# A change to a kernel

A Trainium2 kernel in Tile for eight cores. Each change is traced through the code before it is run; then its result is given, and at the end why.

## The inputs

From the reference program:

~~~python
kernel_name = 'mk_conv_seq_d2_conv_nchw512_3912d8'
~~~

The reference program's inputs, by name, type and shape, before any split over the cores:

~~~text
x: bfloat16 [8, 512, 32, 32]
L0_conv_Wq: bfloat16 [512, 512]
L0_conv_bq: bfloat16 [512]
L0_conv_Wk: bfloat16 [512, 512]
L0_conv_bk: bfloat16 [512]
L0_conv_Wv: bfloat16 [512, 512]
L0_conv_bv: bfloat16 [512]
L0_conv_Wo: bfloat16 [512, 512]
L0_conv_bo: bfloat16 [512]
L0_conv_Wsp: bfloat16 [8, 512]
L0_conv_bsp: bfloat16 [8]
L0_conv_Wse1: bfloat16 [32, 512]
L0_conv_bse1: bfloat16 [32]
L0_conv_Wse2: bfloat16 [512, 32]
L0_conv_bse2: bfloat16 [512]
L0_conv_gamma: bfloat16 [512]
L0_conv_beta: bfloat16 [512]
L1_conv_PE: bfloat16 [32, 32, 32]
L1_conv_Wq: bfloat16 [256, 512]
L1_conv_bq: bfloat16 [256]
L1_conv_Wk: bfloat16 [256, 512]
L1_conv_bk: bfloat16 [256]
L1_conv_Wv: bfloat16 [512, 512]
L1_conv_bv: bfloat16 [512]
L1_conv_W1: bfloat16 [512, 512]
L1_conv_b1: bfloat16 [512]
L1_conv_W2: bfloat16 [512, 512]
L1_conv_b2: bfloat16 [512]
~~~

## The kernel

This version passes the check below.

~~~python
import math
from contextlib import ExitStack
import ml_dtypes
import numpy as np
from concourse import bass, mybir
from concourse.libnrt import PhysicalAddress, get_dma_mask_from_physical, logical_to_physical_core_id
BF = mybir.dt.bfloat16
F32 = mybir.dt.float32
AF = mybir.ActivationFunctionType
OP = mybir.AluOpType
AX = mybir.AxisListType
NT = 8
CT = 4
H = 8
def input_shard_spec():
    return {"x": (("core_a", "core_b", "hbm"), None, None, None)}
def _pool_tables():
    n = np.arange(1024)
    r, c = n // 32, n % 32
    pm = np.zeros((1024, 49), np.float32)
    up = np.zeros((49, 1024), np.float32)
    for i in range(7):
        r0, r1 = math.floor(i * 32 / 7), math.ceil((i + 1) * 32 / 7)
        for j in range(7):
            c0, c1 = math.floor(j * 32 / 7), math.ceil((j + 1) * 32 / 7)
            pm[(r >= r0) & (r < r1) & (c >= c0) & (c < c1), i * 7 + j] = 1.0
    cell = (r * 7 // 32) * 7 + (c * 7 // 32)
    up[cell, n] = 1.0
    return pm, up
SCALE0 = 0.125
SCALE1 = 1.0 / math.sqrt(32.0)
def send_piece(tc, cc, sem, dst_ap, src_ap, first, stores):
    for arm in tc.SwitchCoreId([mybir.EngineType.Pool, mybir.EngineType.SP], n=256):
        rank = arm.logical % 8
        if rank == 0:
            if first:
                cc.wait_entry_barrier(synchronizes=dst_ap(None))
            inc = 0
            for r in range(1, 8):
                src = logical_to_physical_core_id(arm.logical + r, arm.node_id_4, trn_type="TRN2")
                inc += bin(get_dma_mask_from_physical(src, arm.pa.phys)).count("1")
            cc.wait_inc(sem, inc, acquire=dst_ap(None))
            stores()
        else:
            dst = logical_to_physical_core_id(arm.logical - rank, arm.node_id_4, trn_type="TRN2")
            pa = PhysicalAddress.from_phys(dst, node_id=arm.node_id_4)
            cc.remote_dma(dst_ap(rank), src_ap, remote_sem=sem, pid=pa.pnc, routing_id=pa.rid,
                          dma_engine_mask=get_dma_mask_from_physical(arm.pa.phys, dst))
def kernel(tc, ins, outs):
    nc = tc.nc
    out = outs[0]
    pm_np, up_np = _pool_tables()
    pm_d = nc.inline_tensor(np.ascontiguousarray(pm_np.reshape(8, 128, 49).transpose(1, 0, 2)), name="pm_tab")
    up_d = nc.inline_tensor(up_np.astype(ml_dtypes.bfloat16), name="up_tab")
    id_d = nc.inline_tensor(np.eye(128).astype(ml_dtypes.bfloat16), name="id_tab")
    hm_np = np.zeros((128, 2), np.float32)
    for i in range(2):
        hm_np[(np.arange(128) % 64) // 32 == i, i] = 1.0
    hmask_d = nc.inline_tensor(hm_np, name="hmask_tab")
    def mm(*a, **k):
        return tc.keep_in_program_order(nc.tensor.matmul(*a, **k))
    def pin(inst, on=True):
        return tc.keep_in_program_order(inst) if on else inst
    def trn(*a):
        return tc.keep_in_program_order(nc.tensor.transpose(*a))
    with ExitStack() as es:
        cp = es.enter_context(tc.sbuf_pool(name="const", bufs=1))
        ep = es.enter_context(tc.sbuf_pool(name="epool", bufs=14))
        sp = es.enter_context(tc.sbuf_pool(name="small", bufs=2))
        ps_av = es.enter_context(tc.psum_pool(name="ps_av", bufs=1))
        ps0 = ExitStack()
        ps_s = ps0.enter_context(tc.psum_pool(name="ps_s0", bufs=2))
        ps_pj = ps0.enter_context(tc.psum_pool(name="ps_pj", bufs=2))
        def slot(dt=F32):
            return ps_s.tile([128, 2, 512] if dt == F32 else [128, 4, 512], dt, tag="s", name="s")
        bsrc = ["pj"]
        flip = [0]
        def bank(dt=F32):
            shape = [128, 1, 512] if dt == F32 else [128, 2, 512]
            if bsrc[0] == "pj":
                return ps_pj.tile(shape, dt, tag="pj", name="pj")
            if bsrc[0] == "av":
                flip[0] ^= 1
                return ps_av.tile(shape, dt, tag=f"av{flip[0]}", name="pj")
            return slot(dt)
        def accs():
            return [ps_av.tile([128, 512], F32, tag=f"av{j}", name=f"av{j}") for j in range(2)]
        xs = cp.tile([128, CT, 1024], BF, name="xs", tag="tx")
        xin = ins["x"].rearrange("b (t p) h w -> p (b t) (h w)", p=128)
        for t in range(CT):
            (nc.sync if t % 2 == 0 else nc.scalar).dma_start(out=xs[:, t, :], in_=xin[:, t, :])
        wse1 = cp.tile([32, 512], BF, name="wse1")
        nc.sync.dma_start(out=wse1[:], in_=ins["L0_conv_Wse1"][:, :])
        ident = cp.tile([128, 128], BF, name="ident")
        nc.scalar.dma_start(out=ident[:], in_=id_d[:, :])
        wse2 = cp.tile([128, CT, 32], BF, name="wse2")
        nc.scalar.dma_start(out=wse2[:], in_=ins["L0_conv_Wse2"].rearrange("(t p) j -> p t j", p=128))
        wT = {}
        for nm in ["L0_conv_Wq", "L0_conv_Wk", "L0_conv_Wv", "L0_conv_Wo", "L1_conv_Wq", "L1_conv_Wk",
                   "L1_conv_Wv", "L1_conv_W1", "L1_conv_W2"]:
            ro = ins[nm].shape[0]
            w = cp.tile([128, CT, ro], BF, name="wT_" + nm, tag="tw_" + nm)
            nc.sync.dma_start_transpose(out=w[:, :, :], in_=ins[nm][:, :])
            wT[nm] = w
        col = {}
        vcols = {}
        def load_vecs(tag, vecs):
            n = sum(k for _, k in vecs)
            vrow = cp.tile([n, 128], BF, name="vrow" + tag)
            o = 0
            for name, k in vecs:
                if k == 2:
                    for c in range(2):
                        for d in range(2):
                            nc.gpsimd.dma_start(out=vrow[o:o + 2, d * 64 + c * 32:d * 64 + c * 32 + 32],
                                                in_=ins[name].rearrange("(k c d e) -> c d k e", k=2, c=2, d=2)[c, d])
                else:
                    nc.gpsimd.dma_start(out=vrow[o:o + k, :], in_=ins[name].rearrange("(k p) -> k p", p=128))
                col[name] = (tag, o)
                o += k
            return vrow
        def turn_vecs(tag, vrow):
            n = vrow.shape[0]
            p = bank(BF)
            trn(p[:, 0, 0:n], vrow[:, :], ident[0:n, 0:n])
            vcols[tag] = cp.tile([128, n], F32, name="vcol" + tag)
            nc.vector.tensor_copy(vcols[tag][:], p[:, 0, 0:n])
        def vc(name, t, k=1):
            tag, o = col[name]
            return vcols[tag][:, o + t:o + t + k]
        def vcd(name, t):
            tag, o = col[name]
            return vcols[tag][:, bass.ds(t + o, 1)]
        vrow_a = load_vecs("a", [("L0_conv_bse2", 4), ("L0_conv_bq", 4), ("L0_conv_bk", 4)])
        bse1 = cp.tile([32, 1], BF, name="bse1")
        nc.gpsimd.dma_start(out=bse1[:], in_=ins["L0_conv_bse1"].rearrange("(p f) -> p f", f=1))
        wsp = cp.tile([8, 512], BF, name="wsp")
        nc.gpsimd.dma_start(out=wsp[:], in_=ins["L0_conv_Wsp"][:, :])
        rows = cp.tile([1, 512 * 2 + 8], BF, name="rows")
        nc.gpsimd.dma_start(out=rows[:, 1024:1032], in_=ins["L0_conv_bsp"].rearrange("(o f) -> o f", o=1))
        pm = cp.tile([128, NT, 49], F32, name="pm", tag="toT")
        nc.gpsimd.dma_start(out=pm[:], in_=pm_d[:, :, :])
        up = cp.tile([49, 1024], BF, name="up")
        nc.gpsimd.dma_start(out=up[:], in_=up_d[:, :])
        vrow_b = load_vecs("b", [("L0_conv_bv", 4), ("L0_conv_gamma", 4), ("L0_conv_beta", 4), ("L1_conv_b1", 4),
                                 ("L1_conv_b2", 4), ("L1_conv_bq", 2), ("L1_conv_bk", 2)])
        for i, nm in enumerate(["L0_conv_bo", "L1_conv_bv"]):
            nc.gpsimd.dma_start(out=rows[:, 512 * i:512 * (i + 1)], in_=ins[nm].rearrange("(o f) -> o f", o=1))
        hmask = cp.tile([128, 2], F32, name="hmask")
        nc.gpsimd.dma_start(out=hmask[:], in_=hmask_d[:, :])
        k1 = cp.tile([128, 2, 1024], BF, name="k1")
        def load_pe():
            for t in range(2):
                for j in range(4):
                    nc.gpsimd.dma_start(out=k1[32 * j:32 * j + 32, t, :], in_=ins["L1_conv_PE"].rearrange("d h w -> d (h w)"))
        load_pe()
        ones = cp.tile([1, 128], BF, name="ones")
        nc.vector.memset(ones[:], 1.0)
        onesc = cp.tile([128, 1], F32, name="onesc")
        nc.vector.memset(onesc[:], 1.0)
        e8 = cp.tile([1, 128], BF, name="e8")
        nc.vector.memset(e8[:], 0.0)
        nc.vector.memset(e8[:, 8:9], 1.0)
        xpow = cp.tile([128, 1], F32, name="xpow")
        nc.vector.memset(xpow[:], -0.5)
        mrow = cp.tile([128, 1024], BF, name="mrow")
        mv = cp.tile([128, CT, 128], BF, name="mv")
        psum_x = cp.tile([128, CT], F32, name="psum_x")
        xf = cp.tile([128, CT, 1024], BF, name="xf", tag="txf")
        for t in range(CT):
            nc.vector.tensor_scalar(xf[:, t, :], xs[:, t, :], 1.0, 0.0, OP.mult, OP.add, accum_out=psum_x[:, t:t + 1])
        w_ps = slot(BF)
        for t in range(CT):
            trn(w_ps[:, 0, t * 32:(t + 1) * 32], wse1[:, t * 128:(t + 1) * 128], ident[0:32, 0:32])
        for t in range(CT):
            trn(w_ps[0:32, 2, t * 128:(t + 1) * 128], wse2[:, t, :], ident[:, :])
        wse1T = cp.tile([128, CT, 32], BF, name="wse1T")
        nc.scalar.copy(wse1T[:], w_ps[:, 0, 0:128].rearrange("p (t k) -> p t k", t=CT))
        wse2T = cp.tile([32, 512], BF, name="wse2T")
        nc.scalar.copy(wse2T[:], w_ps[0:32, 2, :])
        turn_vecs("a", vrow_a)
        w3_ps = slot(BF)
        for t in range(CT):
            trn(w3_ps[:, 0, t * 8:t * 8 + 8], wsp[:, t * 128:(t + 1) * 128], ident[0:8, 0:8])
        wspT = cp.tile([128, CT, 8], BF, name="wspT")
        nc.scalar.copy(wspT[:], w3_ps[:, 0, 0:32].rearrange("p (t k) -> p t k", t=CT))
        pooled = cp.tile([128, CT], BF, name="pooled")
        nc.vector.tensor_scalar(pooled[:], psum_x[:], 1.0 / 1024, None, OP.mult)
        h_ps = slot()
        for t in range(CT):
            mm(h_ps[0:32, 0, 0:1], wse1T[:, t, :], pooled[:, t:t + 1], start=t == 0, stop=t == CT - 1)
        h1 = cp.tile([32, 1], BF, name="h1")
        nc.vector.tensor_scalar(h1[:], h_ps[0:32, 0, 0:1], bse1[:], 0.0, OP.add, OP.max)
        for t in range(CT):
            mm(h_ps[:, 1, t:t + 1], wse2T[:, t * 128:(t + 1) * 128], h1[:], start=True, stop=True)
        cw = cp.tile([128, CT], F32, name="cw")
        nc.vector.tensor_tensor(cw[:], h_ps[:, 1, 0:CT], vc("L0_conv_bse2", 0, 4), OP.add)
        nc.scalar.activation(cw[:], cw[:], AF.Tanh, scale=0.5)
        nc.vector.tensor_scalar(cw[:], cw[:], 0.5, 0.5, OP.mult, OP.add)
        for t in (0, 3, 1, 2):
            if t == 3:
                nc.scalar.activation(xf[:, t, :], xs[:, t, :], AF.Copy, scale=cw[:, t:t + 1])
            else:
                nc.vector.tensor_scalar(xf[:, t, :], xs[:, t, :], cw[:, t:t + 1], None, OP.mult)
        sp_ps = slot()
        for n in range(NT):
            for t in range(CT):
                mm(sp_ps[:, 0, n * 8:n * 8 + 8], xs[:, t, n * 128:(n + 1) * 128], wspT[:, t, :],
                   start=(n == 0 and t == 0), stop=False, skip_group_check=True)
        for n in range(NT):
            mm(sp_ps[:, 0, n * 8:n * 8 + 8], ones[:, 0:128], rows[:, 1024:1032], start=False, stop=True, skip_group_check=True)
        th = cp.tile([128, 64], F32, name="th")
        nc.scalar.activation(th[:], sp_ps[:, 0, 0:64], AF.Tanh, scale=0.5)
        mgb = cp.tile([49, 8], BF, name="mgb")
        mtok = cp.tile([128, NT, H], F32, name="mtok")
        minv = cp.tile([128, NT, H], F32, name="minv")
        def mask_cells():
            p = bank()
            for n in range(NT):
                mm(p[0:49, 0, 0:8], pm[:, n, :], th[:, n * 8:n * 8 + 8], start=n == 0, stop=n == NT - 1)
            nc.vector.tensor_scalar(mgb[:], p[0:49, 0, 0:8], 0.0, None, OP.is_gt)
        def mask_tokens():
            p = bank()
            for n in range(NT):
                mm(p[:, 0, n * 8:n * 8 + 8], up[:, n * 128:(n + 1) * 128], mgb[:], start=True, stop=True)
            nc.vector.tensor_copy(mtok[:], p[:, 0, 0:64].rearrange("p (n h) -> p n h", n=NT))
            nc.vector.tensor_copy(v0[:, :, :, 64:65], mtok[:].unsqueeze(3))
            nc.vector.tensor_scalar(minv[:], mtok[:], -1.0, 1.0, OP.mult, OP.add)
        def mask_rows():
            nc.vector.memset(mrow[:], 1.0)
            for c in range(2):
                p = bank()
                mm(p[0:8, 0, :], mgb[:], up[:, c * 512:(c + 1) * 512], start=True, stop=True)
                nc.vector.tensor_scalar(mrow[0:8, c * 512:(c + 1) * 512], p[0:8, 0, :], -1.0, 1.0, OP.mult, OP.add)
        qk0 = cp.tile([128, 2, CT, 1024], BF, name="qk0", tag="tqk0")
        q0, k0 = qk0[:, 0], qk0[:, 1]
        v01 = cp.tile([128, NT * H * 65 + NT * 512], BF, name="v01", tag="tv01")
        v0 = v01[:, 0:NT * H * 65].rearrange("p (m h d) -> p m h d", m=NT, h=H)
        v1 = v01[:, NT * H * 65:].rearrange("p (m c) -> p m c", m=NT)
        est = cp.tile([128, 16, 2, 512], BF, name="est", tag="tbig")
        X1 = cp.tile([128, CT, 1024], BF, name="X1")
        qz = cp.tile([128, 2, 2, 1024], BF, name="qz")
        oT = cp.tile([128, CT, 1024], BF, name="oT", tag="toT")
        u9 = cp.tile([128, 512], BF, name="u9")
        bvb = cp.tile([128, 512], BF, name="bvb")
        wqk1 = {}
        dens = cp.tile([128, 128], F32, name="dens")
        denall = dens[:, 0:64].rearrange("p (a t j n) -> p a t j n", a=2, t=CT, j=2)
        tot0 = dens[:, 64:96].rearrange("p (h m j) -> p h m j", h=CT, m=4)
        sum1 = dens[:, 96:128].rearrange("p (h m j) -> p h m j", h=CT, m=4)
        sum0 = cp.tile([128, CT, 4, 2, 2], F32, name="sum0")
        def hsl(a):
            return slice(a * 512, (a + 1) * 512)
        def proj0(p, b, dst, w, bn, t, c, act=False):
            for ct in range(CT):
                mm(p[:, b, :], wT[w][:, ct, t * 128:(t + 1) * 128], xf[:, ct, hsl(c)], start=ct == 0, stop=ct == CT - 1)
            yield
            if act:
                nc.scalar.activation(dst[:, t, hsl(c)], p[:, b, :], AF.Identity, bias=vc(bn, t))
            else:
                nc.vector.tensor_scalar(dst[:, t, hsl(c)], p[:, b, :], vc(bn, t), None, OP.add)
        def q_0(p, b, t, c, act=False):
            return proj0(p, b, q0, "L0_conv_Wq", "L0_conv_bq", t, c, act)
        def k_0(p, b, t, c, act=False):
            return proj0(p, b, k0, "L0_conv_Wk", "L0_conv_bk", t, c, act)
        def v_0(p, b, m):
            for ct in range(CT):
                mm(p[:, b, :], xf[:, ct, m * 128:(m + 1) * 128], wT["L0_conv_Wv"][:, ct, :], start=ct == 0, stop=ct == CT - 1)
            yield
            mb = mtok[:, m, :].unsqueeze(2).to_broadcast([128, H, 64])
            nc.vector.tensor_tensor(v0[:, m, :, 0:64], p[:, b, :].rearrange("p (h d) -> p h d", h=H), mb, OP.mult)
            vdone.add(m)
        vdone = set()
        def mean_rows(p, b):
            xmean = cp.tile([128, CT], BF, name="xmean")
            nc.vector.tensor_tensor(xmean[:], pooled[:], cw[:], OP.mult)
            for t in range(CT):
                for ct in range(CT):
                    mm(p[:, b, t:t + 1], wT["L0_conv_Wv"][:, ct, t * 128:(t + 1) * 128], xmean[:, ct:ct + 1],
                       start=ct == 0, stop=ct == CT - 1)
            yield
            nc.vector.memset(mv[:], 0.0)
            for t in range(CT):
                for j in range(2):
                    nc.vector.tensor_copy(mv[64 * j:64 * j + 64, t, 2 * t + j:2 * t + j + 1], p[64 * j:64 * j + 64, b, t:t + 1])
                nc.vector.tensor_copy(mv[:, t, 8:9], vc("L0_conv_bv", t))
        def u_rows(p, b):
            for ct in range(CT):
                mm(p[:, b, :], mv[:, ct, :], wT["L0_conv_Wo"][:, ct, :], start=ct == 0, stop=False)
            mm(p[:, b, :], e8[:], rows[:, 0:512], start=False, stop=True)
            yield
            nc.vector.tensor_copy(u9[:], p[:, b, :])
        def bv_rows(p, b):
            mm(p[:, b, :], ones[:, 0:128], rows[:, 512:1024], start=True, stop=True)
            yield
            nc.vector.tensor_copy(bvb[:], p[:, b, :])
        def prep_l1():
            for nm in ("L1_conv_Wq", "L1_conv_Wk"):
                w = cp.tile([128, CT, 256], BF, name="wp_" + nm)
                src = wT[nm][:].rearrange("p t (k c d e) -> p t k c d e", k=2, c=2, d=2)
                dst = w[:].rearrange("p t (k d c e) -> p t k d c e", k=2, c=2, d=2)
                for t in range(CT):
                    for k in range(2):
                        for c in range(2):
                            nc.gpsimd.tensor_copy(dst[:, t, k, :, c, :], src[:, t, k, c, :, :])
                wqk1[nm] = w
            start_qk()
        def start_qk():
            for t in range(2):
                for i in range(2):
                    nc.vector.tensor_scalar(qz[:, t, i, :], k1[:, t, :], vc("L1_conv_bq", t), hmask[:, i:i + 1], OP.add, OP.mult)
                nc.vector.tensor_scalar(k1[:, t, :], k1[:, t, :], vc("L1_conv_bk", t), None, OP.add)
        at = {}
        atT = {}
        yn = {}
        def half_tiles(a):
            at[a] = cp.tile([128, 4, 512], BF, name=f"at{a}", tag="tat")
            atT[a] = cp.tile([128, CT, 512], BF, name=f"atT{a}", tag=f"tatT{a}")
            yn[a] = cp.tile([128, 4, 512], BF, name=f"yn{a}", tag="tyn")
        def s_0(u):
            a, t, m = u
            s = slot()
            ms = slice(m * 128, (m + 1) * 128)
            for j in range(2):
                mm(s[:, j, :], k0[64 * j:64 * j + 64, t, ms], q0[64 * j:64 * j + 64, t, hsl(a)], start=True, stop=True)
            e = ep.tile([128, 2, 512], BF, tag="e", name="e")
            nc.scalar.activation(e[:], s[:], AF.Exp, scale=SCALE0)
            return e
        def av_0(a, t, m, e, av):
            for n in range(4):
                for j in range(2):
                    mm(av[j][:, n * 65:n * 65 + 65], e[:, j, n * 128:(n + 1) * 128], v0[:, m, 2 * t + j, :],
                       start=(m == 0 and n == 0), stop=m == NT - 1, skip_group_check=True)
        def fin_0(a, t, av):
            den = denall[:, a, t]
            mi = minv[:, 4 * a:4 * a + 4, 2 * t:2 * t + 2].rearrange("p n h -> p h n")
            mk = mtok[:, 4 * a:4 * a + 4, 2 * t:2 * t + 2].rearrange("p n h -> p h n")
            avv = [av[j][:, 0:260].rearrange("p (n d) -> p n d", n=4) for j in range(2)]
            r = sp.tile([128, 2, 4], F32, tag="r", name="r")
            for j in range(2):
                nc.vector.tensor_tensor(den[:, j], avv[j][:, :, 64], mi[:, j], OP.add)
            nc.vector.reciprocal(r[:], den)
            nc.vector.tensor_tensor(r[:], r[:], mk, OP.mult)
            for j in range(2):
                h = 2 * t + j
                nc.vector.tensor_tensor(at[a][:, :, h * 64:(h + 1) * 64], avv[j][:, :, 0:64],
                                        r[:, j].unsqueeze(2).to_broadcast([128, 4, 64]), OP.mult)
        def tr_at(p, b, a, t):
            for n in range(4):
                trn(p[:, b, n * 128:(n + 1) * 128], at[a][:, n, t * 128:(t + 1) * 128], ident[:])
            yield
            pin(nc.vector.tensor_copy(atT[a][:, t, :], p[:, b, :]), a == 1)
        def wo_ln(p, b, a, n):
            ns = slice((4 * a + n) * 128, (4 * a + n + 1) * 128)
            y = p[:, b, :]
            mm(y, mrow[:, ns], u9[:], start=True, stop=False, skip_group_check=True)
            for ct in range(CT):
                mm(y[:, ct * 128:(ct + 1) * 128], xf[:, ct, ns], ident[:], start=False, stop=False, skip_group_check=True)
            for ct in range(CT):
                mm(y, atT[a][:, ct, n * 128:(n + 1) * 128], wT["L0_conv_Wo"][:, ct, :], start=False, stop=ct == CT - 1, skip_group_check=True)
            yield
            yield from norm(y, yn[a][:, n, :], a == 1)
        def norm(y, dst, on=False):
            st = sp.tile([128, 6], F32, tag="st", name="st")
            pin(nc.vector.bn_stats(st[:], y), on)
            mvv = sp.tile([128, 2], F32, tag="mvv", name="mvv")
            pin(nc.vector.bn_aggr(mvv[:], st[:]), on)
            rs = sp.tile([128, 1], F32, tag="rs", name="rs")
            pin(nc.vector.tensor_scalar(rs[:], mvv[:, 1:2], 1e-5, None, OP.add), on)
            nc.gpsimd.tensor_tensor(rs[:], rs[:], xpow[:], OP.pow)
            yield
            pin(nc.vector.tensor_scalar(dst, y, mvv[:, 0:1], rs[:], OP.subtract, OP.mult), on)
        def tr_x1(p, b, a, ct):
            for n in range(4):
                trn(p[:, b, n * 128:(n + 1) * 128], yn[a][:, n, ct * 128:(ct + 1) * 128], ident[:])
            yield
            pin(nc.vector.tensor_scalar(X1[:, ct, hsl(a)], p[:, b, :], vc("L0_conv_gamma", ct), vc("L0_conv_beta", ct), OP.mult, OP.add), a == 1)
        def proj1(p, b, nm, t, c):
            for ct in range(CT):
                mm(p[:, b, :], wqk1[nm][:, ct, t * 128:(t + 1) * 128], X1[:, ct, hsl(c)], start=ct == 0, stop=ct == CT - 1)
        def q_1(p, b, t, c):
            proj1(p, b, "L1_conv_Wq", t, c)
            yield
            for i in range(2):
                qd = qz[:, t, i, hsl(c)]
                nc.vector.scalar_tensor_tensor(qd, p[:, b, :], hmask[:, i:i + 1], qd, OP.mult, OP.add)
        def k_1(p, b, t, c):
            proj1(p, b, "L1_conv_Wk", t, c)
            yield
            nc.vector.tensor_tensor(k1[:, t, hsl(c)], p[:, b, :], k1[:, t, hsl(c)], OP.add)
        def v_1(p, b, m):
            for ct in range(CT):
                mm(p[:, b, :], X1[:, ct, m * 128:(m + 1) * 128], wT["L1_conv_Wv"][:, ct, :], start=ct == 0, stop=ct == CT - 1)
            yield
            pin(nc.vector.tensor_tensor(v1[:, m, :], p[:, b, :], bvb[:], OP.add), m < 4)
        def s_1pair(hp, m, c, e):
            t, i = divmod(hp, 2)
            s = slot()
            ms = slice(m * 128, (m + 1) * 128)
            for j in range(2):
                mm(s[:, j, :], k1[64 * j:64 * j + 64, t, ms], qz[64 * j:64 * j + 64, t, i, hsl(c)], start=True, stop=True)
            nc.scalar.activation(e, s[:], AF.Exp, scale=SCALE1)
        def sums(hp, m, e, part):
            for j in range(2):
                jk = sp.tile([128, 512], BF, tag="jk", name="jk")
                nc.vector.tensor_scalar(jk[:], e[:, j, :], 1.0, 0.0, OP.mult, OP.add, accum_out=sum0[:, hp, m, j, part:part + 1])
        def s_1full(hp, m):
            t, i = divmod(hp, 2)
            ms = slice(m * 128, (m + 1) * 128)
            s = [slot(), slot()]
            for c in range(2):
                for j in range(2):
                    mm(s[j][:, c, :], k1[64 * j:64 * j + 64, t, ms], qz[64 * j:64 * j + 64, t, i, hsl(c)], start=True, stop=True)
            es_ = []
            for j in range(2):
                e = ep.tile([128, 2, 512], BF, tag="e", name="e")
                nc.scalar.activation(e[:], s[j][:], AF.Exp, scale=SCALE1, accum_out=sum1[:, hp, m - 4, j:j + 1])
                es_.append(e)
            return es_
        vn = {}
        def vscale0(hp):
            sm = sp.tile([128, 4, 2], F32, tag="sm", name="sm")
            nc.vector.tensor_tensor(tot0[:, hp], sum0[:, hp, :, :, 0], sum0[:, hp, :, :, 1], OP.add)
            nc.vector.reciprocal(sm[:], tot0[:, hp])
            w = cp.tile([128, 8, 2, 64], BF, tag="tw_L1_conv_W" + "qk"[hp % 2], name="vn")
            nc.vector.tensor_tensor(w[:, 0:4], v1[:, 0:4, hp * 128:(hp + 1) * 128].rearrange("p m (h d) -> p m h d", h=2),
                                    sm[:].unsqueeze(3).to_broadcast([128, 4, 2, 64]), OP.mult)
            vn[hp] = w
        def vscale1(hp, m):
            sm = sp.tile([128, 2], F32, tag="sm1", name="sm1")
            nc.vector.reciprocal(sm[:], sum1[:, hp, m - 4, :])
            nc.vector.tensor_tensor(vn[hp][:, m], v1[:, m, hp * 128:(hp + 1) * 128].rearrange("p (h d) -> p h d", h=2),
                                    sm[:].unsqueeze(2).to_broadcast([128, 2, 64]), OP.mult)
        def av_1(hp, m, ea, eb, av):
            for c in range(2):
                for j, e in enumerate((ea[c], eb[c])):
                    mm(av[c][64 * j:64 * j + 64, :], vn[hp][:, m, j, :], e, start=m == 0, stop=m == NT - 1)
        def fin_1(hp, c, av, act):
            (nc.scalar.copy if act else nc.vector.tensor_copy)(oT[:, hp, hsl(c)], av[c][:])
        def chunk(*work, dt=F32):
            if bsrc[0] != "s" and (dt == F32 or len(work) > 2):
                per = 1 if dt == F32 else 2
                for i in range(0, len(work), per):
                    p = bank(dt)
                    parts = [f(p, b, *args) for b, (f, *args) in enumerate(work[i:i + per])]
                    for g in parts:
                        next(g)
                    for g in parts:
                        for _ in g:
                            pass
                return
            p = bank(dt)
            parts = [f(p, b, *args) for b, (f, *args) in enumerate(work)]
            for g in parts:
                next(g)
            for g in parts:
                for _ in g:
                    pass
        half_tiles(0)
        L0U = [(a, t, m) for a in range(2) for t in range(CT) for m in range(NT)]
        held = {}
        def begin(key, *w, dt=F32):
            def run():
                p = bank(dt)
                held[key] = [f(p, b, *args) for b, (f, *args) in enumerate(w)]
                for g in held[key]:
                    next(g)
            return run
        def step(*keys):
            def run():
                for k in keys:
                    for g in held[k]:
                        next(g, None)
            return run
        def work(*w, dt=F32):
            return lambda: chunk(*w, dt=dt)
        bg = {
            0: [work((v_0, 0), (v_0, 1))],
            1: [work((k_0, 1, 0), (k_0, 1, 1))],
            2: [work((q_0, 1, 0), (v_0, 2))],
            3: [work((v_0, 3), (v_0, 4))],
            4: [work((v_0, 5),)],
            5: [work((v_0, 6), (k_0, 2, 0))],
            6: [work((v_0, 7), (k_0, 2, 1))],
            7: [work((q_0, 2, 0),)],
            8: [work((k_0, 3, 0),), lambda: turn_vecs("b", vrow_b)],
            9: [work((k_0, 3, 1),), prep_l1],
            10: [work((q_0, 3, 0),)],
            12: [mask_rows, work((tr_at, 0, 0), (tr_at, 0, 1), dt=BF)],
            13: [work((q_0, 0, 1),)],
            14: [work((mean_rows,),), work((bv_rows,),)],
            15: [work((u_rows,),)],
            16: [lambda: half_tiles(1), work((q_0, 1, 1),)],
            17: [work((tr_at, 0, 2), (tr_at, 0, 3), dt=BF)],
            18: [work((wo_ln, 0, 0),)],
            19: [work((wo_ln, 0, 1),)],
            20: [work((wo_ln, 0, 2),)],
            21: [work((wo_ln, 0, 3),)],
            22: [work((q_0, 2, 1),)],
            23: [work(*[(tr_x1, 0, ct) for ct in range(CT)], dt=BF)],
            24: [work((k_1, 0, 0),)],
            25: [work((q_1, 0, 0),)],
            26: [work((q_0, 3, 1),)],
            27: [work((k_1, 1, 0),)],
            28: [work((q_1, 1, 0),)],
            29: [work((tr_at, 1, 0), (tr_at, 1, 1), dt=BF), work((v_1, 0),)],
            30: [work((tr_at, 1, 2), dt=BF), work((v_1, 1),)],
            32: [begin("v", (v_1, 2), (v_1, 3))],
            33: [work((tr_at, 1, 3), dt=BF), step("v")],
            34: [begin(0, (wo_ln, 1, 0)), begin(1, (wo_ln, 1, 1)), step(0, 1, 0)],
            35: [begin(2, (wo_ln, 1, 2)), step(1, 2)],
            36: [begin(3, (wo_ln, 1, 3)), step(2, 3, 3)],
            38: [work(*[(tr_x1, 1, ct) for ct in range(CT)], dt=BF)],
            39: [work((q_1, 0, 1),)],
            40: [work((k_1, 0, 1),), work((v_1, 4),)],
            41: [work((v_1, 5),)],
            42: [work((v_1, 6),), work((v_1, 7),)],
            43: [work((q_1, 1, 1),)],
            45: [work((k_1, 1, 1),)],
        }
        def pump(i):
            for f in bg.pop(i, ()):
                f()
        pend = []
        cur = {}
        def do_av0(limit, keep):
            n = 0
            while pend and n < limit and len(pend) > keep and pend[0][2] in vdone:
                a, t, m, e = pend.pop(0)
                if m == 0:
                    if n:
                        pump(ses)
                    cur["av"] = accs()
                av_0(a, t, m, e, cur["av"])
                if m == NT - 1:
                    fin_0(a, t, cur["av"])
                n += 1
        ses = 0
        chunk((q_0, 0, 0), (k_0, 0, 0, True))
        for s_i in range(32):
            for u in L0U[2 * s_i:2 * s_i + 2]:
                pend.append((*u, s_0(u)))
            if s_i == 0:
                mask_cells()
                chunk((k_0, 0, 1, True),)
                mask_tokens()
            do_av0(3, 2)
            pump(ses)
            ses += 1
        ps0.close()
        ps_s = es.enter_context(tc.psum_pool(name="ps_s1", bufs=3))
        bsrc[0] = "s"
        for s_i in range(8):
            for k in range(2):
                hp, m = divmod(2 * s_i + k, 4)
                s_1pair(hp, m, 0, est[:, hp * 4 + m])
            do_av0(2, 0)
            pump(ses)
            if s_i == 0:
                bsrc[0] = "av"
            if s_i >= 6:
                for m in (2 * s_i - 12, 2 * s_i - 11):
                    sums(0, m, est[:, m], 0)
            ses += 1
        assert not pend
        eb = {}
        def av_step(hp, m):
            a0, a1 = (est[:, hp * 4 + m], eb[hp, m]) if m < 4 else eb[hp, m]
            if m < 4:
                av_1(hp, m, (a0[:, 0, :], a1[:, 0, :]), (a0[:, 1, :], a1[:, 1, :]), cur["av"])
            else:
                av_1(hp, m, (a0[:, 0, :], a0[:, 1, :]), (a1[:, 0, :], a1[:, 1, :]), cur["av"])
        for hp in range(CT):
            for s_i in range(2):
                for m in (2 * s_i, 2 * s_i + 1):
                    e = ep.tile([128, 2, 512], BF, tag="e", name="e")
                    s_1pair(hp, m, 1, e[:])
                    eb[hp, m] = e
                    sums(hp, m, e, 1)
                if hp:
                    av_step(hp - 1, 4 + s_i)
                pump(ses)
                ses += 1
            vscale0(hp)
            for m in range(4, 8):
                eb[hp, m] = s_1full(hp, m)
                vscale1(hp, m)
                if hp and m < 6:
                    av_step(hp - 1, m + 2)
                if m == 5:
                    pump(ses)
                    bsrc[0] = "s"
                    if hp:
                        for c in range(2):
                            fin_1(hp - 1, c, cur["av"], False)
                    cur["av"] = accs()
                if hp < CT - 1:
                    sums(hp + 1, m - 4, est[:, hp * 4 + m], 0)
                for mm_ in ({6: (0, 1, 2), 7: (3, 4, 5)} if hp == CT - 1 else {6: (0, 1), 7: (2, 3)}).get(m, ()):
                    av_step(hp, mm_)
                pump(ses)
                ses += 1
        mj = sp.tile([1, 1], F32, tag="mj", name="mj")
        tc.keep_in_program_order(nc.scalar.activation(mj[:], xpow[0:1, :], AF.Mish))
        w1p = slot()
        def w1_q0(cts):
            for ct in cts:
                for oc in range(CT):
                    mm(w1p[:, oc // 2, (oc % 2) * 256:(oc % 2) * 256 + 256], wT["L1_conv_W1"][:, ct, oc * 128:(oc + 1) * 128],
                       oT[:, ct, 0:256], start=ct == 0 and oc % 2 == 0, stop=ct == CT - 1, skip_group_check=True)
        ea, ebb = eb[CT - 1, 6]
        av_1(CT - 1, 6, (ea[:, 0, :], ea[:, 1, :]), (ebb[:, 0, :], ebb[:, 1, :]), cur["av"])
        w1_q0(range(CT - 1))
        ea, ebb = eb[CT - 1, 7]
        av_1(CT - 1, 7, (ea[:, 0, :], ea[:, 1, :]), (ebb[:, 0, :], ebb[:, 1, :]), cur["av"])
        assert not bg, bg
        for qt, f in enumerate((nc.vector.tensor_copy, nc.vector.tensor_copy, nc.scalar.copy, nc.scalar.copy)):
            f(oT[:, CT - 1, qt * 256:(qt + 1) * 256], cur["av"][qt // 2][:, (qt % 2) * 256:(qt % 2) * 256 + 256])
        tc.keep_in_program_order(nc.tensor.addr_align(256, 0, 0))
        w1_q0((CT - 1,))
        good = cp.tile([128, 128], F32, name="good")
        cnt = cp.tile([128, 1], F32, name="cnt")
        nc.vector.tensor_scalar(good[:], dens[:], 1e-25, None, OP.is_ge)
        nc.vector.scalar_tensor_tensor(good[:], dens[:], 1e25, good[:], OP.is_le, OP.mult, accum_out=cnt[:])
        fp = slot()
        mm(fp[0:1, 0, 0:1], cnt[:], onesc[:], start=True, stop=True)
        flag = cp.tile([1, 1], mybir.dt.int32, name="flag")
        nc.vector.tensor_scalar(flag[:], fp[0:1, 0, 0:1], 16383.5, None, OP.is_lt)
        def safe_all():
            ssb = cp.tile([128, 1024], F32, name="ssb", tag="tw_L0_conv_Wq")
            e2 = cp.tile([128, 2, 1024], BF, name="e2", tag="tw_L0_conv_Wk")
            e, eT = e2[:, 0, :], e2[:, 1, :]
            fa, fb, fc, fd = (x[:].rearrange("p a n -> p (a n)") for x in (at[1], yn[1], atT[0], atT[1]))
            kst, xst, hst = fa[:, 0:1024], fa[:, 1024:1536], fa[:, 1536:2048]
            bm = [fb[:, 0:1024], fb[:, 1024:2048]]
            vst = fc[:, 0:1040].rearrange("p (m j d) -> p m j d", m=NT, j=2)
            qst, ob, mst, kmb = (fc[:, 1040 + 128 * k:1168 + 128 * k] for k in range(4))
            ynb, xb, qs2 = fd[:, 0:512], fd[:, 512:1024], fd[:, 1024:2048]
            wst = fb[:, 0:512]
            def flat(ap):
                return ap.rearrange("p a n -> p (a n)")
            def four(ap):
                return ap.rearrange("p (a n) -> p a n", a=CT)
            load_pe()
            start_qk()
            with tc.For_i(0, CT) as t:
                nc.scalar.copy(kst, k0[:, bass.ds(t, 1), :].rearrange("p a n -> p (a n)"))
                nc.vector.tensor_copy(vst, v0[:, :, bass.ds(2 * t, 2), :])
                for j in range(2):
                    nc.vector.tensor_scalar(ob, ident[:, bass.ds(2 * t + j, 1)].to_broadcast([128, 128]), -8e9, None, OP.mult)
                    p = slot()
                    for c in range(2):
                        mm(p[:, c, :], ob, mrow[:, hsl(c)], start=True, stop=True)
                    nc.vector.tensor_copy(bm[j], flat(p[:]))
                with tc.For_i(0, NT) as n:
                    nc.scalar.copy(qst, flat(q0[:, bass.ds(t, 1), bass.ds(n * 128, 128)]))
                    for j in range(2):
                        rw = slice(64 * j, 64 * j + 64)
                        s = slot()
                        for c in range(2):
                            mm(s[:, c, :], qst[rw], kst[rw, hsl(c)], start=True, stop=True)
                        nc.vector.tensor_tensor(ssb[:], flat(s[:]), bm[j], OP.add)
                        mx = sp.tile([128, 1], F32, tag="mx", name="mx")
                        nc.vector.tensor_reduce(mx[:], ssb[:], AX.X, OP.max)
                        nc.vector.tensor_scalar(mx[:], mx[:], -SCALE0, None, OP.mult)
                        nc.scalar.activation(e, ssb[:], AF.Exp, bias=mx[:], scale=SCALE0)
                        pt = slot(BF)
                        for mb in range(NT):
                            trn(pt[:, mb // 4, (mb % 4) * 128:(mb % 4) * 128 + 128], e[:, mb * 128:(mb + 1) * 128], ident[:])
                        nc.vector.tensor_copy(eT, flat(pt[:, 0:2, :]))
                        o = accs()[0]
                        for mb in range(NT):
                            mm(o[:, 0:65], eT[:, mb * 128:(mb + 1) * 128], vst[:, mb, j, :], start=mb == 0, stop=mb == NT - 1)
                        r = sp.tile([128, 1], F32, tag="rr", name="rr")
                        nc.vector.tensor_tensor(r[:], o[:, 64:65], flat(minv[:, bass.ds(n, 1), bass.ds(2 * t + j, 1)]), OP.add)
                        nc.vector.reciprocal(r[:], r[:])
                        nc.vector.tensor_tensor(r[:], r[:], flat(mtok[:, bass.ds(n, 1), bass.ds(2 * t + j, 1)]), OP.mult)
                        nc.vector.tensor_scalar(ob[:, 64 * j:64 * j + 64], o[:, 0:64], r[:], None, OP.mult)
                    pt = slot(BF)
                    trn(pt[:, 0, 0:128], ob, ident[:])
                    nc.vector.tensor_copy(hm[:, bass.ds(t, 1), bass.ds(n * 128, 128)], pt[:, 0:1, 0:128])
            with tc.For_i(0, NT) as n:
                ns = bass.ds(n * 128, 128)
                nc.scalar.copy(four(xst), xf[:, :, ns])
                nc.scalar.copy(four(hst), hm[:, :, ns])
                nc.scalar.copy(mst, mrow[:, ns])
                y = slot()[:, 0, :]
                mm(y, mst, u9[:], start=True, stop=False, skip_group_check=True)
                for ct in range(CT):
                    mm(y[:, ct * 128:(ct + 1) * 128], xst[:, ct * 128:(ct + 1) * 128], ident[:], start=False, stop=False, skip_group_check=True)
                for ct in range(CT):
                    mm(y, hst[:, ct * 128:(ct + 1) * 128], wT["L0_conv_Wo"][:, ct, :], start=False, stop=ct == CT - 1, skip_group_check=True)
                for _ in norm(y, ynb):
                    pass
                pt = slot(BF)
                for ct in range(CT):
                    trn(pt[:, 0, ct * 128:(ct + 1) * 128], ynb[:, ct * 128:(ct + 1) * 128], ident[:])
                for ct in range(CT):
                    nc.vector.tensor_scalar(xb[:, ct * 128:(ct + 1) * 128], pt[:, 0, ct * 128:(ct + 1) * 128],
                                            vc("L0_conv_gamma", ct), vc("L0_conv_beta", ct), OP.mult, OP.add)
                nc.scalar.copy(X1[:, :, ns], four(xb))
                p = slot()
                for w, nm in enumerate(("L1_conv_Wq", "L1_conv_Wk")):
                    for t in range(2):
                        for ct in range(CT):
                            mm(p[:, 0, (2 * w + t) * 128:(2 * w + t) * 128 + 128], wqk1[nm][:, ct, t * 128:(t + 1) * 128],
                               xb[:, ct * 128:(ct + 1) * 128], start=w + t + ct == 0, stop=ct == CT - 1, skip_group_check=True)
                for ct in range(CT):
                    mm(p[:, 1, :], xb[:, ct * 128:(ct + 1) * 128], wT["L1_conv_Wv"][:, ct, :], start=ct == 0, stop=ct == CT - 1)
                pq, pk = (p[:, 0, 256 * w:256 * w + 256].rearrange("p (t n) -> p t n", t=2) for w in range(2))
                for i in range(2):
                    qd = qz[:, :, i, ns]
                    nc.vector.scalar_tensor_tensor(qd, pq, hmask[:, i:i + 1], qd, OP.mult, OP.add)
                nc.vector.tensor_tensor(k1[:, :, ns], pk, k1[:, :, ns], OP.add)
                nc.vector.tensor_tensor(v1[:, bass.ds(n, 1), :], p[:, 1:2, :], bvb[:].unsqueeze(1), OP.add)
            qv = qz[:].rearrange("p t i n -> p (t i) n")
            with tc.For_i(0, 2) as t:
                nc.scalar.copy(kst, flat(k1[:, bass.ds(t, 1), :]))
                with tc.For_i(0, 2) as i:
                    nc.scalar.copy(qs2, flat(qv[:, bass.ds(2 * t + i, 1), :]))
                    nc.vector.memset(ssb[:], 0.0)
                    with tc.For_i(0, NT) as m:
                        nc.scalar.copy(kmb, kst[:, bass.ds(m * 128, 128)])
                        for j in range(2):
                            s = slot()
                            for c in range(2):
                                mm(s[:, c, :], kmb[64 * j:64 * j + 64], qs2[64 * j:64 * j + 64, hsl(c)], start=True, stop=True)
                            mx = sp.tile([128, 1], F32, tag="mx", name="mx")
                            nc.vector.tensor_reduce(mx[:], flat(s[:]), AX.X, OP.max)
                            nc.vector.tensor_scalar(mx[:], mx[:], -SCALE1, None, OP.mult)
                            sm = sp.tile([128, 1], F32, tag="rr", name="rr")
                            nc.scalar.activation(e2[:, j, :], flat(s[:]), AF.Exp, bias=mx[:], scale=SCALE1, accum_out=sm[:])
                            nc.vector.reciprocal(sm[:], sm[:])
                            nc.vector.tensor_scalar(ob[:, 64 * j:64 * j + 64], flat(v1[:, bass.ds(m, 1), bass.ds((4 * t + 2 * i + j) * 64, 64)]),
                                                    sm[:], None, OP.mult)
                        o = slot()
                        for j in range(2):
                            for c in range(2):
                                mm(o[64 * j:64 * j + 64, c, :], ob[:, 64 * j:64 * j + 64], e2[:, j, hsl(c)], start=True, stop=True)
                        nc.vector.tensor_tensor(ssb[:], ssb[:], flat(o[:]), OP.add)
                    nc.vector.tensor_copy(flat(oT[:, bass.ds(2 * t + i, 1), :]), ssb[:])
            for w, src in (("L1_conv_W1", oT), ("L1_conv_W2", hm)):
                with tc.For_i(0, CT) as oc:
                    nc.vector.tensor_copy(four(wst), wT[w][:, :, bass.ds(oc * 128, 128)])
                    p = slot()
                    for ct in range(CT):
                        mm(p[:, 0, :], wst[:, ct * 128:(ct + 1) * 128], src[:, ct, 0:512], start=ct == 0, stop=ct == CT - 1)
                    if src is oT:
                        nc.scalar.activation(flat(hm[:, bass.ds(oc, 1), 0:512]), p[:, 0, :], AF.Mish, bias=vcd("L1_conv_b1", oc))
                    else:
                        nc.vector.scalar_tensor_tensor(flat(fin[0][:, bass.ds(oc, 1), :]), p[:, 0, 0:256], vcd("L1_conv_b2", oc),
                                                       flat(X1[:, bass.ds(oc, 1), 0:256]), OP.add, OP.add)
        hm = cp.tile([128, CT, 1024], BF, name="hm", tag="tx")
        fin01 = cp.tile([128, 2, CT, 256], BF, name="fin01", tag="tw_L0_conv_Wv")
        fin = [fin01[:, 0], fin01[:, 1]]
        big = cp.tile([128, 2, 7, CT, 256], BF, name="recv01", tag="tbig")
        rt = [[ep.tile([128, CT, 256], BF, tag="e", name="recv") for _ in range(7)] for _ in range(2)]
        recv = [[big[:, q, r] for r in range(7)] for q in range(2)] + [[x[:] for x in q] for q in rt]
        def quarter(w, src, qt, ocs, evac):
            p = slot()
            qs = slice(qt * 256, (qt + 1) * 256)
            for ct in range(CT):
                for i, oc in enumerate(ocs):
                    mm(p[:, i // 2, (i % 2) * 256:(i % 2) * 256 + 256], wT[w][:, ct, oc * 128:(oc + 1) * 128], src[:, ct, qs],
                       start=ct == 0 and i % 2 == 0, stop=ct == CT - 1, skip_group_check=True)
            for i, oc in enumerate(ocs):
                evac(oc, qs, p[:, i // 2, (i % 2) * 256:(i % 2) * 256 + 256])
        def w1(qt):
            quarter("L1_conv_W1", oT, qt, range(CT), lambda oc, qs, po: nc.scalar.activation(
                hm[:, oc, qs], po, AF.Mish, bias=vc("L1_conv_b1", oc)))
        def w2(qt, ocs=range(CT)):
            quarter("L1_conv_W2", hm, qt, ocs, lambda oc, qs, po: nc.vector.scalar_tensor_tensor(
                fin[qt][:, oc, :], po, vc("L1_conv_b2", oc), X1[:, oc, qs], OP.add, OP.add))
        with tc.collective(replica_groups=[list(range(8))], shared_outs=[big[:]] + [x[:] for q in rt for x in q], sems=6) as cc:
            npiece = [0]
            def send(qt, ocs=range(CT)):
                qs = slice(qt * 256, (qt + 1) * 256)
                os_ = slice(ocs[0], ocs[-1] + 1)
                def stores():
                    for r in range(8):
                        nc.sync.dma_start(
                            out=out[r].rearrange("(t p) h w -> p t (h w)", p=128)[:, os_, qs],
                            in_=fin[qt][:, os_] if r == 0 else recv[qt][r - 1][:, os_])
                def dst(rank):
                    if rank is None:
                        return [big[:, qt, :, os_]] if qt < 2 else [x[:, os_] for x in recv[qt]]
                    return recv[qt][rank - 1][:, os_].rearrange("p t n -> p (t n)")
                send_piece(tc, cc, cc.sems[npiece[0]], dst, fin[qt][:, os_].rearrange("p t n -> p (t n)"), npiece[0] == 0, stores)
                npiece[0] += 1
            for oc in range(CT):
                nc.scalar.activation(hm[:, oc, 0:256], w1p[:, oc // 2, (oc % 2) * 256:(oc % 2) * 256 + 256],
                                     AF.Mish, bias=vc("L1_conv_b1", oc))
            w2(0, (0, 1))
            w2(0, (2, 3))
            w1(1)
            bad = nc.values_load(flag[0:1, 0:1], min_val=0, max_val=1,
                                 skip_runtime_bounds_check_because="the flag is a comparison result, 0 or 1")
            with tc.If(bad > 0, preferred_fallthrough_block=False):
                safe_all()
            fin23 = cp.tile([128, 2, CT, 256], BF, name="fin23", tag="tat")
            fin += [fin23[:, 0], fin23[:, 1]]
            send(0, (0, 1))
            send(0, (2, 3))
            w2(1, (0, 1))
            w2(1, (2, 3))
            send(1)
            w1(2)
            w1(3)
            w2(2, (0, 1))
            w2(2, (2, 3))
            send(2)
            w2(3, (0, 1))
            send(3, (0, 1))
            w2(3, (2, 3))
            send(3, (2, 3))
~~~

## The check

Each version is built for the chip and then run in the instruction-level simulator with its race detector on. The run must end, and the outputs must be finite and agree with the reference within bounds. A version can fail by a data race, a semaphore race, a deadlock, NaN or inf, wrong values, a read of memory that it has not written, or a refusal by the build. The simulator fills memory that was never written with NaN and refuses most reads of bytes that still belong to an earlier tile. Tile gives a tile its slot at its first write; tiles of one tag take their slots in the order in which the code first writes them, while other ready work may be reordered; a deadlock over slots is found when the kernel is built.

## Change 1, to the kernel above

~~~diff
--- before.py
+++ after.py
@@ -357,6 +357,8 @@
             for ct in range(CT):
                 mm(y[:, ct * 128:(ct + 1) * 128], xf[:, ct, ns], ident[:], start=False, stop=False, skip_group_check=True)
             for ct in range(CT):
+                if ct == CT - 1 and a == 1:
+                    yield
                 mm(y, atT[a][:, ct, n * 128:(n + 1) * 128], wT["L0_conv_Wo"][:, ct, :], start=False, stop=ct == CT - 1, skip_group_check=True)
             yield
             yield from norm(y, yn[a][:, n, :], a == 1)
@@ -472,6 +474,8 @@
                     for g in held[k]:
                         next(g, None)
             return run
+        def src(to):
+            return lambda: bsrc.__setitem__(0, to)
         def work(*w, dt=F32):
             return lambda: chunk(*w, dt=dt)
         bg = {
@@ -505,12 +509,12 @@
             28: [work((q_1, 1, 0),)],
             29: [work((tr_at, 1, 0), (tr_at, 1, 1), dt=BF), work((v_1, 0),)],
             30: [work((tr_at, 1, 2), dt=BF), work((v_1, 1),)],
-            32: [begin("v", (v_1, 2), (v_1, 3))],
-            33: [work((tr_at, 1, 3), dt=BF), step("v")],
-            34: [begin(0, (wo_ln, 1, 0)), begin(1, (wo_ln, 1, 1)), step(0, 1, 0)],
-            35: [begin(2, (wo_ln, 1, 2)), step(1, 2)],
-            36: [begin(3, (wo_ln, 1, 3)), step(2, 3, 3)],
-            38: [work(*[(tr_x1, 1, ct) for ct in range(CT)], dt=BF)],
+            32: [],
+            33: [begin(0, (wo_ln, 1, 0), (wo_ln, 1, 1)), src("av"), work((tr_at, 1, 3), dt=BF)],
+            34: [begin(2, (wo_ln, 1, 2)), step(0, 0), begin(3, (wo_ln, 1, 3)), step(0)],
+            35: [step(2, 3, 2, 3, 2, 3)],
+            36: [src("s"), begin("v", (v_1, 2), (v_1, 3)), step("v")],
+            38: [work(*[(tr_x1, 1, ct) for ct in range(CT)], dt=BF), src("av")],
             39: [work((q_1, 0, 1),)],
             40: [work((k_1, 0, 1),), work((v_1, 4),)],
             41: [work((v_1, 5),)],
@@ -556,8 +560,6 @@
                 s_1pair(hp, m, 0, est[:, hp * 4 + m])
             do_av0(2, 0)
             pump(ses)
-            if s_i == 0:
-                bsrc[0] = "av"
             if s_i >= 6:
                 for m in (2 * s_i - 12, 2 * s_i - 11):
                     sums(0, m, est[:, m], 0)
~~~

### Trace

1. Hunks in order.
 - `wo_ln`: an extra `yield` before the `ct == 3` matmul when `a == 1`. It touches an open PSUM accumulation over `y` and reads `atT[1][:, 3]`.
 - `src(to)`: a new closure that sets `bsrc[0]`.
 - `bg[32..36]`, `bg[38]`: `v_1` 2 and 3 move from 32 to 36, in tag `s`. `wo_ln(1,0)` and `wo_ln(1,1)` share one `s` slot; `wo_ln(1,2)` and `wo_ln(1,3)` use tags `av0`/`av1`. `tr_x1(1, …)` moves from two `av` banks to one bf16 `s` slot.
 - Phase-two loop: `if s_i == 0: bsrc[0] = "av"` is removed.

2. The name `src`. Is any existing use rebound? `prep_l1` assigns its own `src`, `safe_all` has `for w, src in`, `quarter` takes `src` as a parameter, and `send_piece` is at module level. All are local to their own functions. `bg` holds callables and `pump` does `f()`; `src("av")` returns a lambda. `32: []` is popped and runs nothing, so `assert not bg, bg` still sees every key removed.

3. State entering phase two. `do_av0(3, 2)` has a backlog while `vdone` fills: after session 7, 6 units are pending, then 5, 4, 3, and 2 after session 11. It stays at 2 to session 31. At session 32 `do_av0(2, 0)` consumes (1,3,6) and (1,3,7), and `fin_0(1, 3, …)` writes the last 128 columns of `at[1]`. So `at[1]` is complete before `pump(33)`, and the `av0`/`av1` accumulators have had their last read in program order.

4. Banks. `ps_av` is 2 tags x 1 bank = 2. `ps_s1` is 3 x 4096 bytes = 6 banks. Total 8, unchanged. During session 32, and in session 33 up to `src("av")`, `bsrc` is "s" from `bsrc[0] = "s"`.

5. Session 33. `begin(0, (wo_ln,1,0), (wo_ln,1,1))` calls `bank()`, giving `slot()` of shape [128, 2, 512]; b = 0 and b = 1 are separate 2 KiB banks. Each generator's first `next` issues the `u9` matmul with `start=True` over all 512 columns, four `xf` matmuls, and `atT` for ct 0, 1, 2, then stops. Are those three written? `tr_at` for t = 0, 1 ran at 29 and t = 2 at 30. Then `src("av")`, then `work((tr_at, 1, 3), dt=BF)`: one item and BF, so the split branch is skipped, and `bank(BF)` flips to `av1` with shape [128, 2, 512] bf16 = 2048 bytes. The copy writes `atT[1][:, 3]` before any resumed generator reads it.

6. Can the transposes damage the open groups? The Trainium skill's PSUM page says a `first_mm` clears bits in its own bank and written quadrants only, and that a 2-byte transpose clears its own bank's bits likewise. The transposes write `av1`, and the groups lie in the two banks of the `s` slot. Sessions 33 and 34 also issue `s_1pair` matmuls, into other slots. Two live tiles never share a bank, so each partial sum keeps its bits until `ct == 3` adds to it with `start=False`.

7. Session 34, counting `next` calls. `begin(2, …)` flips to `av0`, [128, 1, 512], b = 0; call 1 halts at the new yield. `step(0, 0)`: call 2 on both generators issues the ct = 3 matmul with `stop=True`; call 3 runs `norm` through the `pow` to its yield. `begin(3, …)` flips to `av1`; its first write waits for the release of the `tr_at` tile, whose copy was issued in 33. `step(0)`: call 4 writes `yn[1][:, 0]` and `yn[1][:, 1]`, then ends; `next(g, None)` absorbs the end. No statistics are read before the fourth weight block is added.

8. Session 35. `step(2, 3, 2, 3, 2, 3)` gives each held generator calls 2, 3 and 4: final matmul, first half of the norm, `yn` write. All four rows of `yn[1]` are issued before 38. For `a == 0`, the added condition is false, so `chunk` sees the former sequence.

9. Small tiles with bufs = 2: `st`, `mvv`, `rs`. Held 0 opens two of each at call 3 and uses them last at call 4, both in 34. Held 2 and 3 open two more in 35. At no point does a third open before the first's last reader has been issued. The pinned vector order follows the code order: tr_at copy, norms of 0 and 1, norms of 2 and 3, then the `v_1` adds. The `pow` on GpSimd is ordered by its data through `rs`. A wait on a later pinned instruction is not present.

10. Do the `s` slots deadlock, since matmuls are kept in program order? Order of first writes: A33, B33, H (held 0), A34, B34, A35, B35, A36, B36, V. H's last matmuls come after A34 and B34 on TensorE. A34 and B34 need the slots of A33 and B33, which their `Exp` reads free; those activations depend only on matmuls already issued. So three slots cover H plus two. A35 takes H's slot or one freed by A34; H's closing matmul and norm precede A35 in the code and need nothing from it. No cycle. Likewise on `av`: old accumulators, tr_at in `av1`, gen 2 in `av0`, gen 3 in `av1`. Gens 2 and 3 finish in 35, and their tags are next used by tiles of sessions 39 and 40. A35 and B35 precede their closing matmuls but need only `s` slots.

11. Session 36. `src("s")`; `begin("v", (v_1, 2), (v_1, 3))` takes an `s` slot with b = 0, 1. It reads `X1[:, ct, 256:512]`, filled by `tr_x1(0, …)` at 23. `step("v")` performs both adds into `v1[:, 2]` and `v1[:, 3]`. Is the first reader later? `vscale0(0)` runs after `pump(41)`, so the move is within bounds.

12. Session 38. `bsrc` is still "s", so `chunk` skips the split, and `bank(BF)` gives [128, 4, 512], b = 0..3, 4096 bytes. Four generators transpose, then four pinned evacuations write `X1[:, ct, 512:1024]`. b = 0 and 1 share a 2 KiB bank, as do 2 and 3; each transpose writes aligned 128-column runs and nothing accumulates there. All transposes precede all reads in code, and Tile orders same-bank TensorE writes against VectorE reads within a tile. Reading bf16 from PSUM is legal for VectorE on the PSUM page.

13. Afterwards, `src("av")` at the end of 38 restores the source for 39 to 43: q_1 gets `av0`, then av1, av0, av1, av0, av1, av0. Each is completed by its `chunk` before `accs()` at hp = 0, m = 5, where `bsrc[0] = "s"` is set as before. Session 45 uses an `s` slot. Was the removed assignment needed anywhere between? Only 33 to 38 lie there, and their sources are set explicitly.

14. Weighing. The arithmetic and order of accumulation within every `y` are unchanged. The riskiest new access is the `ct == 3` matmul resumed into a group left open across other TensorE work; it closes on `work((tr_at, 1, 3), dt=BF)` standing before `step(0, 0)`, with the group's banks owned by a still-live tile. No slot cycle, unwritten read or unordered access was found. The forecast is that the version passes; the remaining doubt is a scheduling stall over the held `s` slot.

Verdict before the run: it passes the check (chance of passing: 90 in 100).

### Result

The version passed the check.

## Why change 1 passed

A near version deadlocked:

~~~text
concourse.bass_interp.DeadlockException: Deadlock detected!
Tile mvv_1738 (needed by I-1739, InstBNStatsAggregate from kernel.py::369) is waiting for a slot of tag 'mvv' (without tag= or offset=, a tile's tag is its name) of pool 'small' (bufs=2); all of that tag's slots are held by mvv_1705, mvv_1712.
If the tiles on a line above must be live at the same time, raise bufs= for their tag or give some of them another tag.
Core 0, ins I-1741, InstTensorScalarPtr from kernel.py::371 deadlocked waiting for instruction I-1739, InstBNStatsAggregate from kernel.py::369 to complete in instruction I-1741
[cut]
~~~

From that version to this one:

~~~diff
--- before.py
+++ after.py
@@ -512,6 +512,6 @@
             32: [],
             33: [begin(0, (wo_ln, 1, 0), (wo_ln, 1, 1)), src("av"), work((tr_at, 1, 3), dt=BF)],
-            34: [begin(2, (wo_ln, 1, 2)), step(0, 0), begin(3, (wo_ln, 1, 3))],
-            35: [step(2, 3, 2, 3, 0, 2, 3)],
+            34: [begin(2, (wo_ln, 1, 2)), step(0, 0), begin(3, (wo_ln, 1, 3)), step(0)],
+            35: [step(2, 3, 2, 3, 2, 3)],
             36: [src("s"), begin("v", (v_1, 2), (v_1, 3)), step("v")],
             38: [work(*[(tr_x1, 1, ct) for ct in range(CT)], dt=BF), src("av")],
~~~

The easiest place to break is `norm`, whose `st`, `mvv` and `rs` come from pool `small` with `bufs=2`. For `a == 1`, each held generator opens an `mvv` on its third `next` and reads it last on its fourth, in `pin(nc.vector.tensor_scalar(dst, y, mvv[:, 0:1], rs[:], OP.subtract, OP.mult), on)`. Held 0 contains two generators, so after `step(0, 0)` both `mvv` slots are taken.

The line that keeps this right is `34: [begin(2, (wo_ln, 1, 2)), step(0, 0), begin(3, (wo_ln, 1, 3)), step(0)]`. Its last `step(0)` issues both final reads before `step(2, 3, 2, 3, 2, 3)` opens a third `mvv`.

The near version put that step into `step(2, 3, 2, 3, 0, 2, 3)`. There generators 2 and 3 reach their third `next` ahead of the `0`. I-1739, `InstBNStatsAggregate`, waits for an `mvv` slot held by mvv_1705 and mvv_1712, which by the order of the calls are held 0's two tiles. The reads that free them are pinned on VectorE behind I-1739. The deciding rule comes from the code and the message: two slots, with pinned order fixing which instruction goes first. A third tile must not be written before an earlier one's last reader in that order.

On a chip. No chip run of this version is shown, and a pass in the simulator leaves that open.

The trace in hindsight. The forecast was right. Step 9 decided it, with step 7's count of calls: held 0 opens two each of `mvv` and `rs` on call 3 and finishes with them on call 4, both in session 34, and held 2 and 3 open two more in 35. The near version's message confirms that tag `mvv` has exactly two slots. Step 9 is wrong in one detail: the last reader of `st` is `bn_aggr`, on call 3, not call 4, so `st` is free earlier than it says; its conclusion stands. The pass settles the doubt left in step 14, a stall over the held `s` slot: in this version none occurred. The near failure came over the `mvv` slots that step 9 counts, not the access that step 14 called riskiest. No verdict rested on left-out lines.

To carry over. When staged generators with pinned instructions are regrouped, list in issue order each small tile's first write and last read per tag, and check that no tile beyond `bufs` is written before an earlier holder's last pinned read.
